# Layer-norm tail reorganised: row scaling moved from GpSimd to VectorE with a later output store, an earlier ScalarE rsqrt step, and fused boundary-penalty subtractions on GpSimd

A Trainium2 kernel in raw Bass, reviewed for correctness before it was run.

## The reference

~~~python
import numpy as np
import jax
import jax.numpy as jnp
def _softmax(x, axis=-1):
    return jax.nn.softmax(x, axis=axis)
def _gelu(x):
    return jax.nn.gelu(x, approximate=True)
def _silu(x):
    return jax.nn.silu(x)
def _sigmoid(x):
    return jax.nn.sigmoid(x)
def _layernorm(x, axis=-1, eps=1e-05):
    m = jnp.mean(x, axis=axis, keepdims=True)
    v = jnp.var(x, axis=axis, keepdims=True)
    return (x - m) / jnp.sqrt(v + eps)
def _scatter_add(tgt, idx, src, axis=0):
    return tgt.at[idx].add(src)
def _segment_sum(src, seg, n):
    return jax.ops.segment_sum(src, seg, n)
kernel_name = 'mk_gnn_resnorm_d1_gnn_r8_062f89'
def setup_inputs(seed: int=0):
    np.random.seed(seed)
    _w = jnp.asarray
    def _rec_inputs():
        import jax
        import jax.numpy as jnp
        _gk = jax.random.key(seed)
        x = -0.0003713 + 1 * jax.random.normal(jax.random.fold_in(_gk, 1), (12500, 256), jnp.float32)
        src = jax.random.randint(jax.random.fold_in(_gk, 2), (200000,), 0, 12500, jnp.int32)
        dst = jax.random.randint(jax.random.fold_in(_gk, 3), (200000,), 0, 12500, jnp.int32)
        _o = jnp.argsort(dst, stable=True)
        src = src[_o]
        dst = dst[_o]
        return (x, src, dst)
    x, src, dst = _rec_inputs()
    def _L0_gnn_setup():
        import jax, jax.numpy as jnp
        import numpy as np
        N_NODES = 6250
        N_EDGES = 50000
        D_IN = 256
        EMBED = 256
        HEADS = 8
        HEAD_DIM = EMBED // HEADS
        def mish(x):
            return x * jnp.tanh(jax.nn.softplus(x))
        key = jax.random.key(seed)
        ks = jax.random.split(key, 8)
        nodes = jax.random.normal(ks[0], (N_NODES, D_IN), dtype=jnp.float32)
        senders = jax.random.randint(ks[1], (N_EDGES,), 0, N_NODES, dtype=jnp.int32)
        receivers = jax.random.randint(ks[2], (N_EDGES,), 0, N_NODES, dtype=jnp.int32)
        s = 1.0 / np.sqrt(D_IN)
        Wi = jax.random.normal(ks[3], (D_IN, HEADS, HEAD_DIM), dtype=jnp.float32) * s
        bi = jnp.zeros((HEADS, HEAD_DIM), dtype=jnp.float32)
        Wj = jax.random.normal(ks[4], (D_IN, HEADS, HEAD_DIM), dtype=jnp.float32) * s
        bj = jnp.zeros((HEADS, HEAD_DIM), dtype=jnp.float32)
        a_w = jax.random.normal(ks[5], (HEAD_DIM,), dtype=jnp.float32) / np.sqrt(HEAD_DIM)
        a_b = jnp.zeros((), dtype=jnp.float32)
        return {'nodes': nodes, 'senders': senders, 'receivers': receivers, 'Wi': Wi, 'bi': bi, 'Wj': Wj, 'bj': bj, 'a_w': a_w, 'a_b': a_b}
    _L0_gnn_all = _L0_gnn_setup()
    _L0_gnn_in = {k: v for k, v in _L0_gnn_all.items() if k in ('Wi', 'bi', 'Wj', 'bj', 'a_w', 'a_b')}
    del _L0_gnn_all
    return {'x': x, 'src': src, 'dst': dst, 'L0_gnn_Wi': _L0_gnn_in['Wi'], 'L0_gnn_bi': _L0_gnn_in['bi'], 'L0_gnn_Wj': _L0_gnn_in['Wj'], 'L0_gnn_bj': _L0_gnn_in['bj'], 'L0_gnn_a_w': _L0_gnn_in['a_w'], 'L0_gnn_a_b': _L0_gnn_in['a_b']}
def reference(x, src, dst, L0_gnn_Wi, L0_gnn_bi, L0_gnn_Wj, L0_gnn_bj, L0_gnn_a_w, L0_gnn_a_b):
    import jax
    import jax.numpy as jnp
    def _L0_gnn_ref(nodes, senders, receivers, Wi, bi, Wj, bj, a_w, a_b):
        import jax, jax.numpy as jnp
        import numpy as np
        N_NODES = 6250
        N_EDGES = 50000
        D_IN = 256
        EMBED = 256
        HEADS = 8
        HEAD_DIM = EMBED // HEADS
        def mish(x):
            return x * jnp.tanh(jax.nn.softplus(x))
        n = nodes.shape[0]
        sent = jnp.einsum('ed,dhk->ehk', nodes[senders], Wi) + bi
        recv = jnp.einsum('ed,dhk->ehk', nodes[receivers], Wj) + bj
        x = mish(sent + recv)
        logits = jnp.einsum('ehk,k->eh', x, a_w) + a_b
        maxs = jax.ops.segment_max(logits, receivers, num_segments=n)
        unnorm = jnp.exp(logits - maxs[receivers])
        denom = jax.ops.segment_sum(unnorm, receivers, num_segments=n)
        weights = unnorm / denom[receivers]
        messages = sent * weights[:, :, None]
        out = jax.ops.segment_sum(messages, receivers, num_segments=n)
        return out.reshape(n, -1)
    x = _layernorm(x + _L0_gnn_ref(x, src, dst, L0_gnn_Wi, L0_gnn_bi, L0_gnn_Wj, L0_gnn_bj, L0_gnn_a_w, L0_gnn_a_b), axis=-1)
    return x
_drawn_inputs = setup_inputs
def setup_inputs(seed=0):
    import zlib
    import numpy as np
    out = dict(_drawn_inputs(seed))
    spreads = {'L0_gnn_bi': (0.0, 0.1), 'L0_gnn_bj': (0.0, 0.735)}
    factors = {}
    for name, (base, spread) in spreads.items():
        noise = np.random.default_rng([zlib.crc32(name.encode()), seed]).standard_normal(out[name].shape)
        drawn = base * np.exp(spread * noise) if base else spread * noise
        out[name] = jnp.asarray(drawn.astype(out[name].dtype))
    for name, factor in factors.items():
        out[name] = (out[name] * factor).astype(out[name].dtype)
    return out
~~~

## The kernel before

This version passed the check below.

Parts that the change does not touch are left out, as marked.

~~~python
from contextlib import ExitStack
import concourse.bass as bass
from concourse import mybir
F32 = mybir.dt.float32
F32R = mybir.dt.float32r
I32 = mybir.dt.int32
ALU = mybir.AluOpType
ACT = mybir.ActivationFunctionType
P = 128
D = 256
HEADS = 8
HD = D // HEADS
TILES = 18
GROUP = 3
GROUPS = TILES // GROUP
COLS = GROUP * P
BLOCK_EDGES = TILES * P
FRAME = TILES + 2
ROW = D + HEADS
XBUFS = 4
BATCH = 3
BIG = 1.0e30
STEP = 2.0 ** 90
NO_NODE = 1 << 14
E_MAX = 1.0e9
EPS = 1e-5
class Block_:
    def __init__(self, u, c, blocks, least=0):
        self.u, self.c, self.blocks, self.least = u, c, blocks, least
        self.fixed = isinstance(u, int)
    def shift(self, d):
        return Block_(self.u, self.c + d, self.blocks, self.least)
    @property
# ... lines 34 to 41 left out
    @property
    def buf(self):
        return self.c % 3
    @property
# ... lines 46 to 56 left out
def gnn_program(nc, x, src, dst, wi, bi, wj, bj, aw, ab, out):
# ... lines 58 to 63 left out
    s_dram = nc.dram_tensor("sent_rows", [blocks * P, D], F32).ap()
    r_dram = nc.dram_tensor("received_rows", [blocks * P, 2 * D], F32).ap()
    srcp = nc.dram_tensor("src_padded", [n_edges + BLOCK_EDGES], I32).ap()
    dstp = nc.dram_tensor("dst_padded", [edge_tiles * P + BLOCK_EDGES], I32).ap()
    state = nc.dram_tensor("node_states", [(blocks + 1) * P, ROW + HEADS], F32).ap()
    ptr_dram = nc.dram_tensor("row_starts", [bounds], I32).ap()
    ctx = ExitStack()
    with ctx:
        def sb(name, shape, dt=F32):
            return ctx.enter_context(nc.sbuf_tensor(name, shape, dt))
        def sem(name):
            return ctx.enter_context(nc.semaphore(name))
# ... lines 76 to 169 left out
        z_ps = ctx.enter_context(nc.psum_tensor("z_ps", [P, 2, 2, 512], F32))
        pm = ctx.enter_context(nc.psum_tensor("pm", [P, 4, 512], F32))
# ... lines 172 to 285 left out
        block = ctx.enter_context(nc.Block())
        def iterations(eng, body, first=-1, last=None, peeled=1):
            last = blocks + 3 if last is None else last
            turns = max((blocks - 2) // 3, peeled)
# ... lines 290 to 295 left out
            for c in range(3 * turns, last + 1):
                body(Block_(0, c, blocks))
        def projected_tiles(eng, body):
            turns = (blocks - 1) // XBUFS
            for a in range(XBUFS):
# ... lines 301 to 312 left out
        def _(sp):
            sp.dma_start(firsts_i[0:1, :], dst.rearrange("(a e) -> a e", a=1)[:, 0:n_edges:P],
                         allow_slow_non_contiguous=True).then_inc(s_first, 16)
            for k in range(2):
                sp.dma_start(w_sb[:, k, 0:D], wi[k * P:(k + 1) * P, :]).then_inc(s_const, 16)
                sp.dma_start(w_sb[:, k, D:2 * D], wj[k * P:(k + 1) * P, :]).then_inc(s_const, 16)
            sp.dma_start(bias[:, 0:D], bi.broadcast_to([P, D])).then_inc(s_const, 16)
            sp.dma_start(bias[:, D:2 * D], bj.broadcast_to([P, D])).then_inc(s_const, 16)
            for g in range(P // HD):
                sp.dma_start(aw_sb[g * HD:(g + 1) * HD, :], aw).then_inc(s_const, 16)
            sp.dma_start(ab_sb[:, :], ab.broadcast_to([P, 1])).then_inc(s_const, 16)
            sp.dma_start(aw_row[:, :], aw.rearrange("c a -> a c").broadcast_to([P, HD])).then_inc(s_const, 16)
            sp.dma_start(srcp[0:n_edges], src).then_inc(s_pad, 16)
            sp.dma_start(dstp[0:n_edges], dst).then_inc(s_pad, 16)
# ... lines 327 to 361 left out
            def blocks_path():
                sp.sem_inc(y_free, 3)
                def load(j):
# ... lines 365 to 367 left out
                    if old.exists:
                        for g in range(GROUPS):
                            sp.wait_ge(gathered[old.buf][g], old.uses(16 * GROUP))
                        sp.sem_inc(sp_passed, 1)
                        sp.wait_ge(prepped, old.count(1, 1))
# ... lines 373 to 382 left out
                def load_x(i):
                    old, k = i.shift(-3), i.buf
                    rows = last_rows if i.is_last else P
                    first_row = i.count(P)
                    if old.exists:
                        sp.wait_ge(yx_done, old.count(1, 1))
                        sp.sem_inc(sp_passed, 1)
                    sp.dma_start(x_buf[0:rows, k, :], x[bass.ds(first_row, rows), :]).then_inc(x_in[k], 16)
                def store_y(b):
                    rows = last_rows if b.is_last else P
                    first_row = b.count(P)
                    sp.wait_ge(y_done, b.count(1, 1))
                    sp.sem_inc(sp_passed, 1)
                    sp.dma_start(out[bass.ds(first_row, rows), :], y_buf[0:rows, b.buf, :]).then_inc(y_out, 16)
                    sp.wait_ge(y_out, b.count(16, 16))
                    sp.sem_inc(y_free, 1)
                load(Block_(0, 0, blocks))
                for a in range(XBUFS):
                    sp.wait_ge(s_r_out[a], stored(a))
                def body(i):
                    if i.shift(2).exists:
                        load(i.shift(2))
                    if i.exists:
                        load_x(i)
                    if i.shift(-3).exists:
                        store_y(i.shift(-3))
                iterations(sp, body)
            def tiles_path():
                for a in range(XBUFS):
                    sp.wait_ge(s_r_out[a], stored(a))
                sp.wait_ge(g_first_made, 1)
                with sp.Fori(0, blocks + 1) as b:
                    sp.dma_start(state[bass.ds(b * P, P), :], g_old[:, :]).then_inc(g_first_out, 16)
                with sp.Fori(0, edge_tiles) as t:
                    sp.wait_ge(g_tile_over, t + 1)
                    sp.sem_inc(sp_passed, 1)
                    sp.dma_start(g_src[:, :], srcp[bass.ds(t * P, P)].rearrange("(p a) -> p a", a=1)).then_inc(g_edges, 16)
                    sp.dma_start(g_dst[:, :], dstp[bass.ds(t * P, P)].rearrange("(p a) -> p a", a=1)).then_inc(g_edges, 16)
                sp.wait_ge(g_tile_over, edge_tiles + 1)
                def finish(b, rows):
                    sp.dma_start(g_old[:, :], state[bass.ds(b * P, P), :]).then_inc(g_rows_in, 16)
                    sp.dma_start(x_buf[0:rows, 0, :], x[bass.ds(b * P, rows), :]).then_inc(g_rows_in, 16)
                    sp.wait_ge(y_done, b + 1)
                    sp.sem_inc(sp_passed, 1)
                    sp.dma_start(out[bass.ds(b * P, rows), :], y_buf[0:rows, 0, :]).then_inc(y_out, 16)
                    sp.wait_ge(y_out, b * 16 + 16)
                    sp.sem_inc(sp_passed, 1)
                with sp.Fori(0, blocks - 1) as b:
                    finish(b, P)
# ... lines 432 to 439 left out
        def _(pool):
# ... lines 441 to 456 left out
                out=edge_row[0:bounds, :], out_offset=None,
                in_=dstp[0:edge_tiles * P].rearrange("(t e) -> t e", e=P),
                in_offset=bass.IndirectOffsetOnAxis(ap=at_tile_i[0:bounds, 0:1], axis=0),
            ).then_inc(s_edge_row, 16)
            def store_s(v, a):
                pool.wait_ge(s_sr, v * XBUFS + (a + 1))
                pool.sem_inc(pool_passed, 1)
                pool.dma_start(s_dram[bass.ds(v * (XBUFS * P) + a * P, P), :],
                               sr[:, a, 0:D]).then_inc(s_s_out[a], 16)
            projected_tiles(pool, store_s)
            for a in range(XBUFS):
                pool.wait_ge(s_s_out[a], stored(a))
            def scale_rows(k, before):
                def step(n):
                    pool.wait_ge(newton, before * 5 + n)
                    pool.sem_inc(pool_passed, 1)
                pool.wait_ge(rs0_done, before + 1)
                pool.sem_inc(pool_passed, 1)
                pool.tensor_scalar(nt[:, 0:1], mv[:, 1:2], EPS, None, ALU.add).then_inc(newton, 1)
                step(1)
                pool.tensor_tensor(nt[:, 1:2], nt[:, 0:1], rs0[:, :], ALU.mult).then_inc(newton, 1)
                step(2)
                pool.tensor_tensor(nt[:, 2:3], nt[:, 1:2], rs0[:, :], ALU.mult).then_inc(newton, 1)
                step(3)
                pool.tensor_scalar(nt[:, 3:4], nt[:, 2:3], -0.5, 1.5, ALU.mult, ALU.add).then_inc(newton, 1)
                step(4)
                pool.tensor_tensor(rs1[:, :], nt[:, 3:4], rs0[:, :], ALU.mult).then_inc(newton, 1)
                step(5)
                pool.tensor_scalar(y_buf[:, k, :], yx[:, :], mv[:, 0:1], rs1[:, 0:1], ALU.subtract,
                                   ALU.mult).then_inc(y_done, 1)
            def blocks_path():
                def gather(j, g):
                    k, old = j.buf, j.shift(-3)
                    if old.exists:
                        pool.wait_ge(out_done, old.count(GROUPS, g + 1))
                        pool.sem_inc(pool_passed, 1)
                    for t in range(GROUP * g, GROUP * (g + 1)):
                        pool.indirect_dma_start(
                            out=s_buf[:, k, t, 0:D], out_offset=None, in_=s_dram,
                            in_offset=bass.IndirectOffsetOnAxis(ap=src_i[:, k, t:t + 1], axis=0),
                        ).then_inc(gathered[k][g], 16)
                def penalties(b):
                    pool.wait_ge(ends_done, b.count(1, 1))
                    pool.sem_inc(pool_passed, 1)
                    if b.positive(1):
                        pool.wait_ge(carry_done, b.count(1))
                        pool.sem_inc(pool_passed, 1)
                    for n in range(2):
                        pool.tensor_tensor(penf[:, n, 1:P], dts[:, 1, 0:P - 1], dts[:, 1 - n, 1:P], ALU.subtract)
                    for n in range(2):
                        last = pool.tensor_tensor(penb[:, n, 0:P - 1], dts[:, n, 0:P - 1], dts[:, 0, 1:P], ALU.subtract)
                    last.then_inc(pens_done, 1)
                def body(j):
                    if j.exists:
                        pool.wait_ge(src_in[j.buf], j.uses(16))
                        pool.sem_inc(pool_passed, 1)
                    for g in range(GROUPS):
                        if j.exists:
                            gather(j, g)
                        if g == 1 and j.shift(-2).exists:
                            penalties(j.shift(-2))
                        b = j.shift(-4)
                        if g == 3 and b.exists:
                            pool.wait_ge(y_free, b.count(1, 1))
                            pool.sem_inc(pool_passed, 1)
                            scale_rows(b.buf, b.count(1))
                iterations(pool, body, first=0, last=blocks + 3, peeled=2)
            def tiles_path():
                pool.wait_ge(g_first_out, 16 * (blocks + 1))
                pool.sem_inc(g_tile_over, 1)
                with pool.Fori(0, edge_tiles) as t:
                    pool.wait_ge(g_index, t + 1)
                    pool.sem_inc(pool_passed, 1)
                    for rows, table, index in ((g_sp[:, 0:D], s_dram, g_src), (g_r[:, :], r_dram, g_node),
                                               (g_old[:, :], state, g_row)):
                        pool.indirect_dma_start(
                            out=rows, out_offset=None, in_=table,
                            in_offset=bass.IndirectOffsetOnAxis(ap=index[:, 0:1], axis=0),
                        ).then_inc(g_gathered, 16)
                    pool.wait_ge(g_new_done, t + 1)
                    pool.sem_inc(pool_passed, 1)
                    pool.indirect_dma_start(
                        out=state, out_offset=bass.IndirectOffsetOnAxis(ap=g_row[:, 0:1], axis=0),
                        in_=g_new[:, :], in_offset=None,
                    ).then_inc(g_scattered, 16)
                    pool.wait_ge(g_scattered, t * 16 + 16)
                    pool.sem_inc(g_tile_over, 1)
                with pool.Fori(0, blocks) as b:
                    scale_rows(0, b)
            pool.wait_ge(s_plan, 1)
            plan_now = pool.value_load(plan[0:1, 0:1], min_val=0, max_val=1)
            with pool.If(plan_now == 0):
                blocks_path()
            with pool.Else():
                tiles_path()
        @block.scalar
        def _(act):
            act.preload_act_table_set("natural_log_exp_and_others")
            def project(v, a):
                act.wait_ge(s_xtr, v * XBUFS + (a + 1))
                if past(v, a, 2):
# ... lines 558 to 569 left out
            def blocks_path():
                def slot(i, g):
# ... lines 572 to 594 left out
                    if j.exists and h % BATCH == BATCH - 1:
# ... lines 596 to 598 left out
                        act.activation(
                            logit[:, j.buf, :, first:first + BATCH * GROUP].rearrange("p h (v t) -> p t v h", t=GROUP),
                            ltt_ps.rearrange("p (t q) -> p t q", t=GROUP)[:, :, 0:BATCH * HEADS].rearrange(
                                "p t (v h) -> p t v h", h=HEADS),
                            ACT.Identity, bias=ab_sb[:, 0:1]).then_inc(logit_done, 1)
                    b = i.shift(-1)
                    if b.exists and g == 1:
                        act.wait_ge(ends_tr, b.count(1, 1))
                        if b.positive(1):
                            act.wait_ge(pens_done, b.count(1))
                        act.activation(dts[:, :, :].rearrange("h a p -> h (a p)"), edge_first_ps,
                                       ACT.Copy).then_inc(ends_done, 1)
                    j, h = behind(i, g, 2)
                    if j.exists and h % BATCH == BATCH - 1:
                        w = h // BATCH
                        act.wait_ge(score_done, j.count(GROUPS, h + 1))
                        if j.positive(2, w):
                            act.wait_ge(ltt_done, j.count(2, w))
                        act.activation(lts[:, :], lt_ps, ACT.Copy).then_inc(lt_done, 1)
                    b = i.shift(-3)
                    if g == 3 and b.exists:
                        act.wait_ge(mv_done, b.count(1, 1))
                        act.activation(lnv[:, :], mv[:, 1:2], ACT.Ln, bias=eps_sb[:, 0:1]).then_inc(lnv_done, 1)
                    if i.exists:
                        act.wait_ge(sq_done, i.count(GROUPS, g + 1))
                        act.activation(e_buf[:, par], e_buf[:, par], ACT.Ln, bias=1.0).then_inc(ln_done, 1)
                    if g == 3 and b.exists:
                        act.wait_ge(lnv_done, b.count(1, 1))
                        act.activation(rs0[:, :], lnv[:, :], ACT.Exp, scale=-0.5).then_inc(rs0_done, 1)
                def body(i):
                    for g in range(GROUPS):
                        slot(i, g)
                iterations(act, body)
            def tiles_path():
                with act.Fori(0, edge_tiles) as t:
                    act.wait_ge(g_z_done, t + 1)
                    act.activation(g_e, g_z, ACT.Exp).then_inc(g_e_done, 1)
                    act.wait_ge(g_cut_done, t + 1)
                    act.activation(g_e, g_e, ACT.Square, bias=1.0).then_inc(g_q_step, 1)
# ... lines 638 to 644 left out
                def finish(b):
                    act.wait_ge(mv_done, b + 1)
                    act.activation(lnv[:, :], mv[:, 1:2], ACT.Ln, bias=eps_sb[:, 0:1]).then_inc(lnv_done, 1)
                    act.wait_ge(lnv_done, b + 1)
                    act.activation(rs0[:, :], lnv[:, :], ACT.Exp, scale=-0.5).then_inc(rs0_done, 1)
# ... lines 650 to 658 left out
        def _(pe):
# ... lines 660 to 689 left out
            def blocks_path():
                def slot(i, g):
# ... lines 692 to 759 left out
                    if j.exists:
# ... lines 761 to 766 left out
                        last.then_inc(out_done, 1)
                def body(i):
                    for g in range(GROUPS):
                        slot(i, g)
# ... lines 771 to 790 left out
        def _(dve):
# ... lines 792 to 794 left out
            dve.memset(carry[:, :, :], -BIG).then_inc(s_dve_const, 1)
            dve.memset(penf[:, :, :], 0.0).then_inc(s_dve_const, 1)
            dve.memset(penb[:, :, :], 0.0).then_inc(s_dve_const, 1)
            for k in range(3):
                dve.memset(nbase[:, k:k + 1], -float(P * k)).then_inc(s_dve_const, 1)
# ... lines 800 to 811 left out
            dve.wait_ge(s_firsts_f, 3)
            dve.reduce_sum(n_tiles_before[:, :], before[:, :], mybir.AxisListType.X).then_inc(s_firsts_f, 1)
            dve.wait_ge(s_firsts_f, 4)
            dve.tensor_scalar(at_tile[:, :], n_tiles_before[:, :], -1.0, 0.0, ALU.add, ALU.max).then_inc(s_firsts_f, 1)
# ... lines 816 to 827 left out
            dve.scalar_tensor_tensor(starts_i[0:bounds, :], at_tile[0:bounds, :], float(P), n_before[0:bounds, :],
                                     ALU.mult, ALU.add).then_inc(s_starts_i, 1)
            dve.wait_ge(s_const, 16 * (8 + P // HD))
            for hf in range(2):
                for q in range(P // HD):
                    for v in range(BATCH):
                        at = v * HEADS + hf * (P // HD) + q
                        last = dve.tensor_scalar(score_w[q * HD:(q + 1) * HD, v, hf, at:at + 1],
                                                 aw_sb[q * HD:(q + 1) * HD, :], -2.0, None, ALU.mult)
            last.then_inc(s_setup, 1)
            def project(v, a):
                dve.wait_ge(s_proj, v * XBUFS + (a + 1))
                if past(v, a, XBUFS):
                    dve.wait_ge(s_s_out[a], v * 16)
                dve.tensor_tensor(sr[:, a, :], z_ps[:, a % 2, 1, :], bias[:, :], ALU.add).then_inc(s_sr, 1)
                if past(v, a, 1):
                    split_lo(v, a - 1)
            def split_lo(v, a):
                dve.wait_ge(s_rhi, v * XBUFS + (a + 1))
                dve.tensor_tensor(rhl[:, a % XBUFS, 1, :], sr[:, a % XBUFS, D:2 * D],
                                  rhl[:, a % XBUFS, 0, :].bitcast(F32), ALU.subtract).then_inc(s_rlo, 1)
            projected_tiles(dve, project)
            split_lo(0, blocks - 1)
            def blocks_path():
                def prep(j, part):
                    k = j.buf
                    if part == 0:
                        dve.wait_ge(dst_in[k], j.uses(16))
                        dve.tensor_scalar(dl[:, k, :], dst_i[:, k, :], nbase[:, k:k + 1], None,
                                          ALU.add).then_inc(prep_step, 1)
                        dve.memset(logit[:, k, :, 0:FRAME:FRAME - 1], -BIG)
                    elif part == 1:
                        dve.wait_ge(prep_step, j.count(3, 1))
                        dve.tensor_scalar(dlb[:, k, :], dl[:, k, :], STEP, None, ALU.mult).then_inc(prep_step, 1)
                        dve.tensor_scalar(nbase[:, k:k + 1], nbase[:, k:k + 1], -3.0 * P, None,
                                          ALU.add).then_inc(prep_step, 1)
                    else:
                        dve.wait_ge(prep_step, j.count(3, 3))
                        dve.tensor_tensor(
                            pen[:, k, 0:HEADS * FRAME].rearrange("p (h f) -> p h f", f=FRAME)[:, :, 2:TILES + 1],
                            dlb[:, k, None, 0:TILES - 1].broadcast_to([P, HEADS, TILES - 1]),
                            dlb[:, k, None, 1:TILES].broadcast_to([P, HEADS, TILES - 1]),
                            ALU.subtract).then_inc(prepped, 1)
                def scans(k):
                    dve.tensor_tensor_scan(fwd[:, :, :].rearrange("p h f -> p (h f)"), pen[:, k, 0:HEADS * FRAME],
# ... lines 873 to 876 left out
                def slot(i, g):
                    par = g % 2
                    coming, before, third = i.shift(1), i.shift(-1), i.shift(-3)
                    if i.exists:
                        dve.wait_ge(exp_done, i.count(GROUPS, g + 1))
                        dve.tensor_scalar(e_buf[:, par], e_buf[:, par], E_MAX, None, ALU.min).then_inc(cut_done, 1)
                    j, h = behind(i, g, 1)
                    if j.exists:
                        if j.positive(GROUPS, h - 1):
                            dve.wait_ge(score_done, j.count(GROUPS, h - 1))
                        for hf in range(2):
                            dve.wait_ge(r_done, j.count(2 * GROUPS, 2 * h + hf + 1))
                            dve.scalar_tensor_tensor(h_buf[:, 1 - par, hf], e_buf[:, 1 - par, hf], 0.5,
                                                     z_ps[:, 1 - par, hf, 0:COLS], ALU.subtract,
                                                     ALU.mult).then_inc(h_done, 1)
                    if g == 1 and third.exists:
                        dve.wait_ge(yx_done, third.count(1, 1))
                        dve.bn_stats(stats[:, :], yx[:, :]).then_inc(stats_done, 1)
                    if g == 0 and coming.exists:
                        prep(coming, 0)
                    if g == 4 and before.exists:
                        dve.wait_ge(carry_tr, before.count(1, 1))
                        dve.tensor_copy(logit[:, before.buf, :, 0:FRAME:FRAME - 1].rearrange("p h a -> p a h"),
                                        carry_ps.rearrange("p (a h) -> p a h", a=2)).then_inc(carry_in, 1)
                    j, h = behind(i, g, -5)
                    if j.exists:
                        old = j.shift(-3)
                        dve.wait_ge(prep_step, j.count(3, 1))
                        if old.exists:
                            dve.wait_ge(out_done, old.count(GROUPS, h + 1))
                        dve.tensor_tensor(
                            sel[:, j.buf, GROUP * h:GROUP * (h + 1), :],
                            node_col[:, None, :].broadcast_to([P, GROUP, P]),
                            dl[:, j.buf, GROUP * h:GROUP * (h + 1), None].broadcast_to([P, GROUP, P]),
                            ALU.is_equal).then_inc(sel_done, 1)
                    if g == 1 and coming.exists:
                        prep(coming, 1)
                    if before.exists and g == 2:
                        dve.wait_ge(logit_done, before.count(2, 2))
                        scans(before.buf).then_inc(scan_done, 1)
                    if before.exists and g == 3:
                        dve.wait_ge(scan_tr, before.count(1, 1))
                        dve.wait_ge(pens_done, before.count(1, 1))
                        dve.tensor_tensor_scan(tf[:, :], penf[:, 0, :], edge_first_ps[:, 0:P], -BIG, ALU.add, ALU.max)
                        dve.tensor_tensor_scan(tb[:, ::-1], penb[:, 0, ::-1], edge_first_ps[:, P:2 * P][:, ::-1], -BIG,
                                               ALU.add, ALU.max).then_inc(tscan_done, 1)
                    if before.exists and g == 4:
                        dve.wait_ge(carry_in, before.count(1, 1))
                        scans(before.buf).then_inc(rescan_done, 1)
                    b = i.shift(-2)
                    if g == GROUPS - 1 and b.exists:
# ... lines 928 to 930 left out
                    if j.exists:
                        dve.wait_ge(p_done, j.count(1, 1))
                        rows = s_buf[:, j.buf, GROUP * h:GROUP * (h + 1), :]
                        sent = rows[:, :, 0:D].rearrange("p j (h c) -> p j h c", h=HEADS)
                        dve.tensor_tensor(sent, sent, rows[:, :, D:ROW][:, :, :, None].broadcast_to([P, GROUP, HEADS, HD]),
                                          ALU.mult).then_inc(msg_done, 1)
                    if before.exists and g == 3:
                        dve.wait_ge(tscan_done, before.count(1, 1))
                        dve.tensor_tensor(carry[:, 0, 1:P], tf[:, 0:P - 1], penf[:, 1, 1:P], ALU.add)
                        dve.tensor_tensor(carry[:, 1, 0:P - 1], tb[:, 1:P], penb[:, 1, 0:P - 1],
                                          ALU.add).then_inc(carry_done, 1)
                    if before.exists and g == 4:
                        dve.wait_ge(rescan_done, before.count(1, 1))
                        dve.tensor_tensor(top[:, :, :], fwd[:, :, 1:TILES + 1], bwd[:, :, 1:TILES + 1],
                                          ALU.max).then_inc(top_done, 1)
                    if g == 1 and coming.exists:
                        prep(coming, 2)
                    if g == 0 and third.exists:
                        dve.wait_ge(acc_read, third.count(1, 1))
                        dve.wait_ge(x_in[third.buf], third.uses(16))
                        dve.wait_ge(y_free, third.count(1, 3))
                        dve.tensor_tensor(yx[:, :], y[:, :], x_buf[:, third.buf, :], ALU.add).then_inc(yx_done, 1)
                    if g == GROUPS - 1 and b.exists:
                        dve.wait_ge(den_done, b.count(1, 1))
                        dve.reciprocal(rden[:, :], den[:, :]).then_inc(rden_done, 1)
                        dve.wait_ge(rden_done, b.count(1, 1))
                        dve.tensor_tensor(y[:, :].rearrange("p (h c) -> p h c", h=HEADS),
                                          acc_ps[:, 0:D].rearrange("p (h c) -> p h c", h=HEADS),
                                          rden[:, :, None].broadcast_to([P, HEADS, HD]), ALU.mult).then_inc(acc_read, 1)
                    if before.exists and g == 4:
                        dve.wait_ge(top_done, before.count(1, 1))
                        dve.tensor_tensor(diff[:, :, :], logit[:, before.buf, :, 1:TILES + 1], top[:, :, :],
                                          ALU.subtract).then_inc(diff_done, 1)
                    if g == 1 and third.exists:
                        dve.wait_ge(stats_done, third.count(1, 1))
                        dve.sem_inc(dve_passed, 1)
                        dve.bn_aggr(mv[:, :], stats[:, :]).then_inc(mv_done, 1)
                def body(i):
                    for g in range(GROUPS):
                        slot(i, g)
                iterations(dve, body)
            def tiles_path():
                dve.memset(g_old[:, 0:ROW], 0.0)
                dve.memset(g_old[:, ROW:ROW + HEADS], -BIG).then_inc(g_first_made, 1)
                with dve.Fori(0, edge_tiles) as t:
                    def step(n):
                        dve.wait_ge(g_step, t * 11 + n)
                    dve.wait_ge(g_edges, t * 32 + 32)
                    dve.tensor_scalar(g_node[:, :], g_dst[:, :], float(n_nodes - 1), None, ALU.min)
                    dve.tensor_scalar(g_row[:, :], g_dst[:, :], float(blocks * P), None, ALU.min)
                    dve.tensor_scalar(g_dstf[:, :], g_dst[:, :], float(blocks * P), None, ALU.min).then_inc(g_index, 1)
                    dve.wait_ge(g_gathered, t * 48 + 48)
                    dve.tensor_tensor(g_h, g_r[:, 0:D], g_r[:, D:2 * D], ALU.add).then_inc(g_step, 1)
                    step(1)
                    dve.tensor_tensor(g_z, g_h, g_sp[:, 0:D], ALU.add).then_inc(g_z_done, 1)
                    dve.wait_ge(g_dst_all, t + 1)
                    dve.tensor_scalar(g_like[:, :], g_dst_ps, g_dstf[:, 0:1], None, ALU.is_equal).then_inc(g_step, 1)
                    step(2)
                    dve.tensor_scalar(g_pen[:, :], g_like[:, :], -1.0, BIG, ALU.add, ALU.mult).then_inc(g_step, 1)
                    dve.wait_ge(g_e_done, t + 1)
                    dve.tensor_scalar(g_e, g_e, E_MAX, None, ALU.min).then_inc(g_cut_done, 1)
                    dve.wait_ge(g_r_done, t + 1)
                    dve.scalar_tensor_tensor(g_h, g_e, 0.5, g_z, ALU.subtract, ALU.mult).then_inc(g_step, 1)
                    step(4)
                    by_head = g_h.rearrange("p (h c) -> p h c", h=HEADS)
                    dve.tensor_tensor(by_head, by_head, aw_row[:, None, :].broadcast_to([P, HEADS, HD]),
                                      ALU.mult).then_inc(g_step, 1)
                    step(5)
                    dve.reduce_sum(g_logit0[:, :], by_head, mybir.AxisListType.X).then_inc(g_step, 1)
# ... lines 1000 to 1015 left out
                    step(9)
                    dve.tensor_tensor(g_drop[:, :], old_max, new_max, ALU.subtract).then_inc(g_step, 1)
                    dve.tensor_tensor(g_args[:, 0, :], g_logit[:, :], new_max, ALU.subtract)
                    step(10)
# ... lines 1020 to 1022 left out
                    dve.tensor_tensor(sent, sent, g_sp[:, D:ROW, None].broadcast_to([P, HEADS, HD]),
                                      ALU.mult).then_inc(g_msg_done, 1)
                    dve.tensor_tensor(g_old[:, 0:D].rearrange("p (h c) -> p h c", h=HEADS),
                                      g_old[:, 0:D].rearrange("p (h c) -> p h c", h=HEADS),
                                      g_fade[:, :, None].broadcast_to([P, HEADS, HD]), ALU.mult)
                    dve.tensor_tensor(g_old[:, D:ROW], g_old[:, D:ROW], g_fade[:, :], ALU.mult).then_inc(g_step, 1)
                    step(11)
                    dve.wait_ge(g_sum_done, t + 1)
                    dve.tensor_tensor(g_new[:, 0:ROW], g_old[:, 0:ROW], g_sum_ps, ALU.add).then_inc(g_new_done, 1)
                def finish(b):
# ... lines 1033 to 1035 left out
                    dve.reciprocal(rden[:, :], den[:, :]).then_inc(rden_done, 1)
                    dve.wait_ge(rden_done, b + 1)
                    dve.tensor_tensor(y[:, :].rearrange("p (h c) -> p h c", h=HEADS),
                                      g_old[:, 0:D].rearrange("p (h c) -> p h c", h=HEADS),
                                      rden[:, :, None].broadcast_to([P, HEADS, HD]), ALU.mult).then_inc(acc_read, 1)
                    dve.wait_ge(acc_read, b + 1)
                    dve.tensor_tensor(yx[:, :], y[:, :], x_buf[:, 0, :], ALU.add).then_inc(yx_done, 1)
                    dve.wait_ge(yx_done, b + 1)
                    dve.bn_stats(stats[:, :], yx[:, :]).then_inc(stats_done, 1)
                    dve.wait_ge(stats_done, b + 1)
                    dve.sem_inc(dve_passed, 1)
                    dve.bn_aggr(mv[:, :], stats[:, :]).then_inc(mv_done, 1)
                with dve.Fori(0, blocks) as b:
                    finish(b)
            dve.wait_ge(s_drops_row, 1)
            dve.reduce_max(unfit[0:1, 0:1], pm[0:1, 3, 0:P], mybir.AxisListType.X)
            dve.wait_ge(s_starts, 16)
            dve.tensor_tensor(runs[:, :], starts[0:1, 1:bounds], starts[0:1, 0:blocks], ALU.subtract).then_inc(s_plan_step, 1)
            dve.wait_ge(s_plan_step, 1)
            dve.reduce_max(unfit[0:1, 1:2], runs[:, :], mybir.AxisListType.X).then_inc(s_plan_step, 1)
            dve.wait_ge(s_plan_step, 2)
            dve.tensor_scalar(unfit[0:1, 2:3], unfit[0:1, 1:2], float(BLOCK_EDGES), None, ALU.is_gt).then_inc(s_plan_step, 1)
            dve.wait_ge(s_plan_step, 3)
            dve.tensor_tensor(unfit[0:1, 3:4], unfit[0:1, 2:3], unfit[0:1, 0:1], ALU.add).then_inc(s_plan_step, 1)
            dve.wait_ge(s_plan_step, 4)
# ... lines 1061 to 1067 left out
_INS = ['x', 'src', 'dst', 'L0_gnn_Wi', 'L0_gnn_bi', 'L0_gnn_Wj', 'L0_gnn_bj', 'L0_gnn_a_w', 'L0_gnn_a_b']
_SHAPES = {'L0_gnn_Wi': (D, D), 'L0_gnn_bi': (1, D), 'L0_gnn_Wj': (D, D), 'L0_gnn_bj': (1, D),
           'L0_gnn_a_w': (HD, 1), 'L0_gnn_a_b': (1, 1)}
def kernel(**inputs):
# ... lines 1072 to 1077 left out
    for name in _INS:
# ... lines 1079 to 1081 left out
        args.append(nc.dram_tensor(f"in_{name}_dram", a.shape, _mybir.dt.from_np(a.dtype), kind="ExternalInput").ap())
    shape = arrays["in_x_dram"].shape
    args.append(nc.dram_tensor("out_0_dram", shape, F32, kind="ExternalOutput").ap())
# ... lines 1085 to 1088 left out
~~~

## The change

The change takes the wide `(yx - mean) * rstd` pass off GpSimd, which also issues the gathers, and runs it on VectorE at group 0 of the slot four blocks later. GpSimd keeps only the five [P, 1] Newton steps in `refine`, and ScalarE computes the starting rsqrt one group earlier so that the result is ready in time. SP stores a block one iteration later, and the SP and VectorE loops peel two turns so that `shift(-4)` is always a real block inside the loop. The four penalty subtractions become two instructions, using a broadcast and a reversed middle axis.

~~~diff
--- before.py
+++ after.py
@@ -403,11 +403,11 @@
                     if i.shift(2).exists:
                         load(i.shift(2))
                     if i.exists:
                         load_x(i)
-                    if i.shift(-3).exists:
-                        store_y(i.shift(-3))
-                iterations(sp, body)
+                    if i.shift(-4).exists:
+                        store_y(i.shift(-4))
+                iterations(sp, body, last=blocks + 4, peeled=2)
             def tiles_path():
                 for a in range(XBUFS):
                     sp.wait_ge(s_r_out[a], stored(a))
                 sp.wait_ge(g_first_made, 1)
@@ -465,9 +465,9 @@
                                sr[:, a, 0:D]).then_inc(s_s_out[a], 16)
             projected_tiles(pool, store_s)
             for a in range(XBUFS):
                 pool.wait_ge(s_s_out[a], stored(a))
-            def scale_rows(k, before):
+            def refine(before):
                 def step(n):
                     pool.wait_ge(newton, before * 5 + n)
                     pool.sem_inc(pool_passed, 1)
                 pool.wait_ge(rs0_done, before + 1)
@@ -480,11 +480,8 @@
                 step(3)
                 pool.tensor_scalar(nt[:, 3:4], nt[:, 2:3], -0.5, 1.5, ALU.mult, ALU.add).then_inc(newton, 1)
                 step(4)
                 pool.tensor_tensor(rs1[:, :], nt[:, 3:4], rs0[:, :], ALU.mult).then_inc(newton, 1)
-                step(5)
-                pool.tensor_scalar(y_buf[:, k, :], yx[:, :], mv[:, 0:1], rs1[:, 0:1], ALU.subtract,
-                                   ALU.mult).then_inc(y_done, 1)
             def blocks_path():
                 def gather(j, g):
                     k, old = j.buf, j.shift(-3)
                     if old.exists:
@@ -500,13 +497,13 @@
                     pool.sem_inc(pool_passed, 1)
                     if b.positive(1):
                         pool.wait_ge(carry_done, b.count(1))
                         pool.sem_inc(pool_passed, 1)
-                    for n in range(2):
-                        pool.tensor_tensor(penf[:, n, 1:P], dts[:, 1, 0:P - 1], dts[:, 1 - n, 1:P], ALU.subtract)
-                    for n in range(2):
-                        last = pool.tensor_tensor(penb[:, n, 0:P - 1], dts[:, n, 0:P - 1], dts[:, 0, 1:P], ALU.subtract)
-                    last.then_inc(pens_done, 1)
+                    pool.tensor_tensor(penf[:, :, 1:P], dts[:, 1:2, 0:P - 1].broadcast_to([HEADS, 2, P - 1]),
+                                       dts[:, ::-1, 1:P], ALU.subtract)
+                    pool.tensor_tensor(penb[:, :, 0:P - 1], dts[:, :, 0:P - 1],
+                                       dts[:, 0:1, 1:P].broadcast_to([HEADS, 2, P - 1]),
+                                       ALU.subtract).then_inc(pens_done, 1)
                 def body(j):
                     if j.exists:
                         pool.wait_ge(src_in[j.buf], j.uses(16))
                         pool.sem_inc(pool_passed, 1)
@@ -516,11 +513,9 @@
                         if g == 1 and j.shift(-2).exists:
                             penalties(j.shift(-2))
                         b = j.shift(-4)
                         if g == 3 and b.exists:
-                            pool.wait_ge(y_free, b.count(1, 1))
-                            pool.sem_inc(pool_passed, 1)
-                            scale_rows(b.buf, b.count(1))
+                            refine(b.count(1))
                 iterations(pool, body, first=0, last=blocks + 3, peeled=2)
             def tiles_path():
                 pool.wait_ge(g_first_out, 16 * (blocks + 1))
                 pool.sem_inc(g_tile_over, 1)
@@ -541,9 +536,9 @@
                     ).then_inc(g_scattered, 16)
                     pool.wait_ge(g_scattered, t * 16 + 16)
                     pool.sem_inc(g_tile_over, 1)
                 with pool.Fori(0, blocks) as b:
-                    scale_rows(0, b)
+                    refine(b)
             pool.wait_ge(s_plan, 1)
             plan_now = pool.value_load(plan[0:1, 0:1], min_val=0, max_val=1)
             with pool.If(plan_now == 0):
                 blocks_path()
@@ -615,15 +610,15 @@
                         if j.positive(2, w):
                             act.wait_ge(ltt_done, j.count(2, w))
                         act.activation(lts[:, :], lt_ps, ACT.Copy).then_inc(lt_done, 1)
                     b = i.shift(-3)
-                    if g == 3 and b.exists:
+                    if g == 2 and b.exists:
                         act.wait_ge(mv_done, b.count(1, 1))
                         act.activation(lnv[:, :], mv[:, 1:2], ACT.Ln, bias=eps_sb[:, 0:1]).then_inc(lnv_done, 1)
                     if i.exists:
                         act.wait_ge(sq_done, i.count(GROUPS, g + 1))
                         act.activation(e_buf[:, par], e_buf[:, par], ACT.Ln, bias=1.0).then_inc(ln_done, 1)
-                    if g == 3 and b.exists:
+                    if g == 2 and b.exists:
                         act.wait_ge(lnv_done, b.count(1, 1))
                         act.activation(rs0[:, :], lnv[:, :], ACT.Exp, scale=-0.5).then_inc(rs0_done, 1)
                 def body(i):
                     for g in range(GROUPS):
@@ -847,8 +842,12 @@
                 dve.tensor_tensor(rhl[:, a % XBUFS, 1, :], sr[:, a % XBUFS, D:2 * D],
                                   rhl[:, a % XBUFS, 0, :].bitcast(F32), ALU.subtract).then_inc(s_rlo, 1)
             projected_tiles(dve, project)
             split_lo(0, blocks - 1)
+            def scale_rows(k, before):
+                dve.wait_ge(newton, before * 5 + 5)
+                dve.tensor_scalar(y_buf[:, k, :], yx[:, :], mv[:, 0:1], rs1[:, 0:1], ALU.subtract,
+                                  ALU.mult).then_inc(y_done, 1)
             def blocks_path():
                 def prep(j, part):
                     k = j.buf
                     if part == 0:
@@ -893,8 +892,11 @@
                         dve.wait_ge(yx_done, third.count(1, 1))
                         dve.bn_stats(stats[:, :], yx[:, :]).then_inc(stats_done, 1)
                     if g == 0 and coming.exists:
                         prep(coming, 0)
+                    if g == 0 and i.shift(-4).exists:
+                        dve.wait_ge(y_free, i.shift(-4).count(1, 1))
+                        scale_rows(i.shift(-4).buf, i.shift(-4).count(1))
                     if g == 4 and before.exists:
                         dve.wait_ge(carry_tr, before.count(1, 1))
                         dve.tensor_copy(logit[:, before.buf, :, 0:FRAME:FRAME - 1].rearrange("p h a -> p a h"),
                                         carry_ps.rearrange("p (a h) -> p a h", a=2)).then_inc(carry_in, 1)
@@ -947,9 +949,8 @@
                         prep(coming, 2)
                     if g == 0 and third.exists:
                         dve.wait_ge(acc_read, third.count(1, 1))
                         dve.wait_ge(x_in[third.buf], third.uses(16))
-                        dve.wait_ge(y_free, third.count(1, 3))
                         dve.tensor_tensor(yx[:, :], y[:, :], x_buf[:, third.buf, :], ALU.add).then_inc(yx_done, 1)
                     if g == GROUPS - 1 and b.exists:
                         dve.wait_ge(den_done, b.count(1, 1))
                         dve.reciprocal(rden[:, :], den[:, :]).then_inc(rden_done, 1)
@@ -967,9 +968,9 @@
                         dve.bn_aggr(mv[:, :], stats[:, :]).then_inc(mv_done, 1)
                 def body(i):
                     for g in range(GROUPS):
                         slot(i, g)
-                iterations(dve, body)
+                iterations(dve, body, last=blocks + 4, peeled=2)
             def tiles_path():
                 dve.memset(g_old[:, 0:ROW], 0.0)
                 dve.memset(g_old[:, ROW:ROW + HEADS], -BIG).then_inc(g_first_made, 1)
                 with dve.Fori(0, edge_tiles) as t:
@@ -1044,8 +1045,9 @@
                     dve.bn_stats(stats[:, :], yx[:, :]).then_inc(stats_done, 1)
                     dve.wait_ge(stats_done, b + 1)
                     dve.sem_inc(dve_passed, 1)
                     dve.bn_aggr(mv[:, :], stats[:, :]).then_inc(mv_done, 1)
+                    scale_rows(0, b)
                 with dve.Fori(0, blocks) as b:
                     finish(b)
             dve.wait_ge(s_drops_row, 1)
             dve.reduce_max(unfit[0:1, 0:1], pm[0:1, 3, 0:P], mybir.AxisListType.X)
~~~

## The check

The check is the build for the chip, then a run in the instruction-level simulator with its race detector on. The run must end, and the outputs must be finite and agree with the reference within bounds. The ways it can end:

A. it passes
B. a data race: two accesses to the same memory (SBUF, PSUM or DRAM) that nothing orders, a PSUM bank conflict among them
C. a semaphore race: a wait that different increments can meet, or an increment or clear that is not ordered with a wait and can change what the wait sees
D. deadlock or hang: instructions wait on each other for ever, whether the build finds the cycle, the simulator stops, or the run times out
E. NaN or inf turns up in an output or on the way
F. wrong values: finite, but they differ from the reference by more than the check allows
G. a read of memory that was never written or still holds another tile's data, or an access out of bounds
H. the build refuses the kernel: no space, an operand or instruction that the hardware rules do not allow, or a check of the builder such as low-precision accumulation
I. the chip stops the program with an error

## The review, before the run

The numbers below use 12500 rows, so `blocks` is 98 and `turns` is 32. A slot (i, g) is group g of iteration i.

**Loop range.** The dynamic loops of SP, GpSimd and VectorE cover indices 6 to 95. With `peeled=2`, `shift(-4)` is at least 2 there, as GpSimd's loop already required. Block 97 is refined by GpSimd at j=101, scaled by VectorE at i=101 and stored by SP at i=101. ScalarE handles it at i=100, inside its default range. Iteration 102 is empty.

**Deadlock at `dve.wait_ge(newton, before * 5 + 5)`, slot (i,0).** The wait needs GpSimd body(i) to reach g=3.
- `penalties(i-2)` in that body already ran, because VectorE waited for its `pens_done` at (i-1,3).
- The gathers up to g=3 need `out_done` for block i-3. VectorE's denominator work for that block at (i-1,5) uses the finished accumulator.
- `rs0_done` for i-4 comes from ScalarE (i-1,2).

None of these needs VectorE at or beyond (i,0).

**Deadlock on ScalarE at g==2.** `mv_done` for i-3 comes from the end of VectorE (i,1). The Square feeding `sq_done` for (i,2) depends on VectorE's cut at (i,2), which is later still. Hence VectorE (i,1) cannot already depend on what follows the moved wait.

**`y_free`.** It starts at 3 and gains 1 per finished store. Block b needs store b-3, so it needs at least b+1, which is `count(1, 1)`. That store is in SP body(b+1), long before VectorE (b+4,0). SP alone increments it.

**`y_buf`.** VectorE writes it after `y_free`, and SP reads it after `y_done`. Each block still increments `y_done` once.

**`rs1`, `rs0`, `nt`, `mv`.** VectorE runs `scale_rows(b)` at (b+4,0) and `bn_aggr(b+1)` at (b+4,1). The next `mv_done` therefore follows the `newton` wait for b and the read of `rs1`. ScalarE's next `rs0` and GpSimd's next `refine` both sit behind that `mv_done`. Dropping `step(5)` loses no ordering. The read of `mv[:, 0:1]` is ordered through `mv_done`, ScalarE, `rs0_done`, GpSimd and `newton`.

**`stats`.** `bn_stats(b+1)` follows the `newton` wait, which implies `bn_aggr(b)` finished.

**`yx`, the place deserving least trust.** The removed `dve.wait_ge(y_free, third.count(1, 3))` kept the next `yx` write behind GpSimd's read. The reader is now VectorE, earlier in the same slot, so only program order separates the read of b from the write of b+1. This is write-after-read on one in-order engine. The Trainium skill's VectorE page warns about same-engine read-after-write, which is a different hazard. The next access that reads the new data has its own `yx_done` wait. Only a detector that also demands a semaphore for same-engine write-after-read would object.

**SP loads.** `load(3)` to `load(5)` already ran with an `old` block before any store in the earlier version, so loads did not lean on the store's waits. `load_x` still waits for `yx_done`.

**Penalties.** For n=0,1, `dts[:, ::-1, 1:P]` gives `dts[:, 1 - n, 1:P]`, and the broadcast supplies `dts[:, 1, 0:P-1]`. `penb` matches likewise. The last instruction still carries `pens_done`. Reversed slices and broadcasts are already used elsewhere. The padding columns keep their memset zeros.

**Tiles path.** `scale_rows(0, b)` ends `finish`. SP loads the next rows only after the store completes, which protects `y_buf` and `yx`.

**Operands and numerics.** It is the same fp32 `tensor_scalar` with two fp32 [P, 1] scalars, all in SBUF. The formula is unchanged.

A 80%, B 8%, C 2%, D 4%, E 1%, F 2%, G 1%, H 2%, I 0%.

Forecast: A

## The result

The version failed with a data race.

~~~text
RaceCondition: Single-core race (core 0)
WRITE(yx) without proper synchronization with prior op READ(yx) which is DVE instruction #434, but this WRITE is only synchronized with DVE instructions through #428.
Prior Instruction I-5266 : DVE TensorScalarPtr wait:S[newton]>=5 out=[dt.float32@y_buf_set:[[768, 128], [1, 256]]] in=[dt.float32@yx_set:[[256, 128], [1, 256]], dt.float32@mv_set:[[2, 128], [1, 1]], dt.float32@rs1_set:[[1, 128], [1, 1]]] op0=AluOpType.subtract reverse0=False op1=AluOpType.mult reverse1=False apply_transpose=False is_tensor_scalar_addr=False is_scalar_tensor_tensor=False is_tensor_tensor_scan=False negate_second_output=False  update:S[y_done]++1
Current Instruction I-5274 : DVE TensorTensor wait:S[x_in1]>=16 out=[dt.float32@yx_set:[[256, 128], [1, 256]]] in=[dt.float32@y_set:[[256, 128], [1, 256]], dt.float32@x_buf_set+256:[[768, 128], [1, 256]]] op=AluOpType.add  update:S[yx_done]++1
~~~

## The repair

A later version passed the same check. Against the failing version:

~~~diff
--- before.py
+++ after.py
@@ -944,18 +944,20 @@
                     if before.exists and g == 4:
                         dve.wait_ge(rescan_done, before.count(1, 1))
                         dve.tensor_tensor(top[:, :, :], fwd[:, :, 1:TILES + 1], bwd[:, :, 1:TILES + 1],
                                           ALU.max).then_inc(top_done, 1)
                     if g == 1 and coming.exists:
                         prep(coming, 2)
                     if g == 0 and third.exists:
                         dve.wait_ge(acc_read, third.count(1, 1))
                         dve.wait_ge(x_in[third.buf], third.uses(16))
+                        if third.positive(1):
+                            dve.wait_ge(y_done, third.count(1))
                         dve.tensor_tensor(yx[:, :], y[:, :], x_buf[:, third.buf, :], ALU.add).then_inc(yx_done, 1)
                     if g == GROUPS - 1 and b.exists:
                         dve.wait_ge(den_done, b.count(1, 1))
                         dve.reciprocal(rden[:, :], den[:, :]).then_inc(rden_done, 1)
                         dve.wait_ge(rden_done, b.count(1, 1))
                         dve.tensor_tensor(y[:, :].rearrange("p (h c) -> p h c", h=HEADS),
                                           acc_ps[:, 0:D].rearrange("p (h c) -> p h c", h=HEADS),
                                           rden[:, :, None].broadcast_to([P, HEADS, HD]), ALU.mult).then_inc(acc_read, 1)
                     if before.exists and g == 4:
~~~

## Why

The fault is a lost ordering on `yx`. It has one buffer, written for each block by `dve.tensor_tensor(yx[:, :], y[:, :], x_buf[:, third.buf, :], ALU.add)` and read later by `scale_rows`.

Before the change, GpSimd did that read. The write for block b then waited on `dve.wait_ge(y_free, third.count(1, 3))`, that is `y_free >= b + 3`. `y_free` starts at 3, so b stores had to be finished, the store of block b-1 among them. SP stores b-1 only after its `y_done`, which the reader of `yx` increments. The removed line therefore carried the read-before-overwrite order.

The change moved the read to VectorE and deleted that wait. The new `y_free` wait in front of `scale_rows`, `count(1, 1)`, asks only for the store of block b-3 and protects `y_buf`, not `yx`.

The message can be counted out.
- `wait:S[newton]>=5` is `before * 5 + 5` with `before` 0, so the reader scales block 0.
- `wait:S[x_in1]>=16` is the first use of x buffer 1, so the writer forms `yx` for block 1.
- Both fall in slot (4, 0): `i.shift(-4)` is block 0 and `i.shift(-3)` is block 1. The read comes first in program order.

The writer's own waits are `acc_read` for block 1, incremented in slot (3, 5), and `x_in`, incremented by a load. Neither follows the read of block 0. In the printed lines of `blocks_path` only SP waits on `y_done`, and VectorE meets the resulting `y_free` step only three blocks later. VectorE's waits therefore prove completion only "through #428", while the reader is #434. The detector did not accept VectorE's program order as completion.

The repair adds, for every block after the first:

`dve.wait_ge(y_done, third.count(1))`

For block b this asks for `y_done >= b`, so the scaling of block b-1 must have completed. That instruction sits earlier in the same slot on the same queue, so the wait cannot deadlock. The guard `third.positive(1)` skips block 0, which has no earlier reader. The `y_done` increment is attached to the reading instruction, so this is a real completion edge and not a way to hide the access from the check.

Putting the old `y_free` line back would not do (reasoned from the code, not run). In SP's body(4), `load_x(4)` comes before `store_y` of block 0 and waits for `yx_done` of block 1. VectorE's write of block 1 would wait for the store of block 0. SP would wait for VectorE, and VectorE for SP. Storing one iteration later creates this cycle.

The fused penalty subtractions, the earlier ScalarE step, `peeled=2` and the removal of `step(5)` have nothing to do with the report. The repair leaves them all as they are, and that version passes.

Counted back from the reader, #428 is the last instruction of slot (3, 5), the one that increments `acc_read`. It is not shown whether any run executed `tiles_path`. There SP loads the next rows only after the store, but the VectorE lines that consume that load are left out.

## On a chip

No run on a chip is shown, so harm is not settled; on the evidence it may be the checker alone that objects. The Trainium skill's VectorE page measures stale data for a read after a write on one engine without a semaphore and says one intervening VectorE op removes it; it measures no write after read between two instructions. By the code, the selection `tensor_tensor` stands between the read and the overwrite in the failing slot, so visible damage there looks unlikely but is not ruled out.

## The review in hindsight

The review found the exact place and the removed wait, called it the place deserving least trust, and still chose A with 8% on B. The step that went wrong is taking this as safe: "only program order separates the read of b from the write of b+1. This is write-after-read on one in-order engine."

It took as likely that the detector treats program order on VectorE as ordering, and added "Only a detector that also demands a semaphore for same-engine write-after-read would object" without testing which kind of detector this was. The skill page it cited states that the drain is no data-visibility fence. That supports no exemption for write-after-read either.

The code gave hints. The passing version puts VectorE waits on VectorE's own semaphores all through, such as `dve.wait_ge(prep_step, j.count(3, 1))`. That wait precedes a rewrite of `nbase`, which the earlier part had read; it also guards a read of the `dl` that the earlier part wrote, so it is a hint and not proof. Having found that only program order stands between the `scale_rows` read and the overwrite, the review had the race in hand.

Its other findings, on `y_free`, `rs1`, the loop range and the penalties, agree with the repaired version passing unchanged there.

## What to carry to other kernels

When a reader moves onto the same engine as the writer of its buffer, keep a semaphore edge from the read's completion to the next overwrite; this race detector did not take program order on VectorE as synchronisation for a write after read. Before deleting a wait, write down every buffer it protects through the chain of increments, since a wait on an output slot may also be what protects an intermediate buffer. Here the cheap replacement was a wait on the semaphore that the reading instruction itself increments.
